# A change to a kernel

A Trainium2 kernel in Tile for eight cores. Each change is traced through the code before it is run; then its result is given, and at the end why.

## The reference

~~~python
import numpy as np
import jax
import jax.numpy as jnp
def _softmax(x, axis=-1):
    return jax.nn.softmax(x, axis=axis)
def _gelu(x):
    return jax.nn.gelu(x, approximate=True)
def _silu(x):
    return jax.nn.silu(x)
def _sigmoid(x):
    return jax.nn.sigmoid(x)
def _layernorm(x, axis=-1, eps=1e-05):
    m = jnp.mean(x, axis=axis, keepdims=True)
    v = jnp.var(x, axis=axis, keepdims=True)
    return (x - m) / jnp.sqrt(v + eps)
def _scatter_add(tgt, idx, src, axis=0):
    return tgt.at[idx].add(src)
def _segment_sum(src, seg, n):
    return jax.ops.segment_sum(src, seg, n)
kernel_name = 'mk_adaln_d1_jaxref_r4_19d30b'
def setup_float32(seed: int=0):
    np.random.seed(seed)
    _w = jnp.asarray
    def _L0_attn_setup():
        import jax, jax.numpy as jnp
        import numpy as np
        import math
        N_HEAD = 16
        HEAD_QKV = 256
        WM_DECAY_LENGTH = 512
        WM_DECAY_RATE = 1.0
        WM_ECHOIC = 16
        def decay_weight_matrix(n):
            dl = WM_DECAY_LENGTH - WM_ECHOIC + 1
            nums = jnp.linspace(0.0, 1.0, dl)
            decay_values = 1.0 - jnp.power(nums, 1.0 / (np.e * WM_DECAY_RATE))
            decay_values = jnp.concatenate([jnp.ones(WM_ECHOIC - 1), decay_values])
            decay_values = decay_values[:n]
            idx = jnp.arange(n)[:, None] - jnp.arange(n)[None, :]
            mat = decay_values[jnp.clip(idx, 0, n - 1)]
            return jnp.tril(mat).astype(jnp.float32)
        key = jax.random.key(0)
        k1, k2, k3 = jax.random.split(key, 3)
        B, T, C = (2, 512, 256)
        x = jax.random.normal(k1, (B, T, C), dtype=jnp.float32)
        W_attn = jax.random.normal(k2, (C, 3 * HEAD_QKV), dtype=jnp.float32) * (1.0 / math.sqrt(C))
        W_proj = jax.random.normal(k3, (HEAD_QKV, C), dtype=jnp.float32) * (1.0 / math.sqrt(HEAD_QKV))
        return {'x': x, 'W_attn': W_attn, 'W_proj': W_proj}
    _L0_attn_in = _L0_attn_setup()
    def _L0_ffn_setup():
        import jax, jax.numpy as jnp
        import numpy as np
        ALPHA = 1.0
        key = jax.random.key(0)
        ks = jax.random.split(key, 7)
        B, S, IN, OUT = (8, 2048, 256, 256)
        RANK, DDIM, UDIM = (4, 100, 50)
        return {'hidden_states': jax.random.normal(ks[0], (B, S, IN), dtype=jnp.float32), 'W': jax.random.normal(ks[1], (OUT, IN), dtype=jnp.float32) * 0.02, 'b': jax.random.normal(ks[2], (OUT,), dtype=jnp.float32) * 0.02, 'lora_down': jax.random.normal(ks[3], (RANK, DDIM), dtype=jnp.float32) * 0.1, 'lora_up': jax.random.normal(ks[4], (UDIM, RANK), dtype=jnp.float32) * 0.1, 'down_aux': jax.random.normal(ks[5], (DDIM, IN), dtype=jnp.float32) * 0.03, 'up_aux': jax.random.normal(ks[6], (OUT, UDIM), dtype=jnp.float32) * 0.03}
    _L0_ffn_in = _L0_ffn_setup()
    _L0_c = _w((lambda *s: np.random.randn(*s).astype(np.float32) * 0.05)(1, 256))
    _L0_wmod = _w((lambda *s: np.random.randn(*s).astype(np.float32) * 0.05)(256, 6 * 256) * 256 ** (-0.5))
    _d = {'L0_attn_x': _L0_attn_in['x'], 'L0_attn_W_attn': _L0_attn_in['W_attn'], 'L0_attn_W_proj': _L0_attn_in['W_proj'], 'L0_ffn_W': _L0_ffn_in['W'], 'L0_ffn_b': _L0_ffn_in['b'], 'L0_ffn_lora_down': _L0_ffn_in['lora_down'], 'L0_ffn_lora_up': _L0_ffn_in['lora_up'], 'L0_ffn_down_aux': _L0_ffn_in['down_aux'], 'L0_ffn_up_aux': _L0_ffn_in['up_aux'], 'L0_c': _L0_c, 'L0_wmod': _L0_wmod}
    _x0 = _d['L0_attn_x']
    _d['L0_attn_x'] = jax.random.normal(jax.random.fold_in(jax.random.key(0), 1), (1, 4096, 256), dtype=_x0.dtype)
    del _x0
    return _d
def reference_float32(L0_attn_x, L0_attn_W_attn, L0_attn_W_proj, L0_ffn_W, L0_ffn_b, L0_ffn_lora_down, L0_ffn_lora_up, L0_ffn_down_aux, L0_ffn_up_aux, L0_c, L0_wmod):
    def _L0_attn_ref(x, W_attn, W_proj):
        import jax, jax.numpy as jnp
        import numpy as np
        import math
        N_HEAD = 16
        HEAD_QKV = 256
        WM_DECAY_LENGTH = 512
        WM_DECAY_RATE = 1.0
        WM_ECHOIC = 16
        def decay_weight_matrix(n):
            dl = WM_DECAY_LENGTH - WM_ECHOIC + 1
            nums = jnp.linspace(0.0, 1.0, dl)
            decay_values = 1.0 - jnp.power(nums, 1.0 / (np.e * WM_DECAY_RATE))
            decay_values = jnp.concatenate([jnp.ones(WM_ECHOIC - 1), decay_values])
            decay_values = decay_values[:n]
            idx = jnp.arange(n)[:, None] - jnp.arange(n)[None, :]
            mat = decay_values[jnp.clip(idx, 0, n - 1)]
            return jnp.tril(mat).astype(jnp.float32)
        B, T, C = x.shape
        hd = HEAD_QKV // N_HEAD
        qkv = x @ W_attn
        q, k, v = jnp.split(qkv, 3, axis=-1)
        q = q.reshape(B, T, N_HEAD, hd).transpose(0, 2, 1, 3)
        k = k.reshape(B, T, N_HEAD, hd).transpose(0, 2, 1, 3)
        v = v.reshape(B, T, N_HEAD, hd).transpose(0, 2, 1, 3)
        att = jnp.einsum('bhqd,bhkd->bhqk', q, k) * (1.0 / math.sqrt(hd))
        causal = jnp.tril(jnp.ones((T, T), dtype=bool))
        att = jnp.where(causal, att, -jnp.inf)
        att = jax.nn.softmax(att, axis=-1)
        att = att * decay_weight_matrix(T)
        y = jnp.einsum('bhqk,bhkd->bhqd', att, v)
        y = y.transpose(0, 2, 1, 3).reshape(B, T, HEAD_QKV)
        return y @ W_proj
    def _L0_ffn_ref(hidden_states, W, b, lora_down, lora_up, down_aux, up_aux):
        import jax, jax.numpy as jnp
        import numpy as np
        ALPHA = 1.0
        lilora_weight = up_aux @ (lora_up @ (lora_down @ down_aux))
        base = jnp.einsum('bsi,oi->bso', hidden_states, W) + b
        delta = jnp.einsum('bsi,oi->bso', hidden_states, lilora_weight)
        return base + ALPHA * delta
    x = L0_attn_x
    mod = (_silu(L0_c) @ L0_wmod).reshape(L0_c.shape[0], 6, 1, -1)
    sa, ca, ga, sb, cb, gb = (mod[:, 0], mod[:, 1], mod[:, 2], mod[:, 3], mod[:, 4], mod[:, 5])
    ga = (2 * (ga >= 0) - 1) * jnp.maximum(jnp.abs(ga), 0.25)
    gb = (2 * (gb >= 0) - 1) * jnp.maximum(jnp.abs(gb), 0.25)
    h = _layernorm(x, axis=-1) * (1 + ca) + sa
    x = x + ga * _L0_attn_ref(h, L0_attn_W_attn, L0_attn_W_proj)
    h = _layernorm(x, axis=-1) * (1 + cb) + sb
    x = x + gb * _L0_ffn_ref(h, L0_ffn_W, L0_ffn_b, L0_ffn_lora_down, L0_ffn_lora_up, L0_ffn_down_aux, L0_ffn_up_aux)
    return x
_drawn_inputs = setup_float32
def setup_float32(seed=0):
    import zlib
    import numpy as np
    out = dict(_drawn_inputs(seed))
    spreads = {}
    factors = {'L0_attn_W_attn': 4.512,
     'L0_attn_W_proj': 4.462,
     'L0_ffn_b': 200.0,
     'L0_ffn_lora_down': 8.0,
     'L0_ffn_lora_up': 8.0,
     'L0_ffn_down_aux': 8.0,
     'L0_ffn_up_aux': 8.0,
     'L0_ffn_W': 8.0}
    for name, (base, spread) in spreads.items():
        noise = np.random.default_rng([zlib.crc32(name.encode()), seed]).standard_normal(out[name].shape)
        drawn = base * np.exp(spread * noise) if base else spread * noise
        out[name] = jnp.asarray(drawn.astype(out[name].dtype))
    for name, factor in factors.items():
        out[name] = (out[name] * factor).astype(out[name].dtype)
    return out
def setup_inputs():
    return {k: jnp.asarray(v).astype(jnp.bfloat16) for k, v in setup_float32(0).items()}
def reference(**inputs):
    out = reference_float32(**{k: v.astype(jnp.float32) for k, v in inputs.items()})
    return jax.tree.map(lambda v: v.astype(jnp.bfloat16), out)
~~~

## The kernel

This version passes the check below.

~~~python
import math
import numpy as np
import concourse.bass as bass
import concourse.tile as tile
from concourse import mybir
from concourse.kernels.custom_comms.mesh import tile_mesh_allgather_device, tile_mesh_alltoall_device
ENG = mybir.EngineType
F32 = mybir.dt.float32
BF = mybir.dt.bfloat16
I32 = mybir.dt.int32
AF = mybir.ActivationFunctionType
OP = mybir.AluOpType
AX = mybir.AxisListType
GROUPS = [list(range(8))]
T, C, HD = 4096, 256, 16
NB = T // 128
NC = T // 512
SCALE = 0.25
SHIFT_RAW = 48.0 / SCALE
DEN_LIMIT = 1.0e37
def input_shard_spec():
    return {}
def kernel(tc: tile.TileContext, ins: dict, outs: list) -> None:
    nc = tc.nc
    out = outs[0]
    x = ins["L0_attn_x"]
    pid = nc.partition_id()
    import contextlib
    with contextlib.ExitStack() as es:
        const = es.enter_context(tc.tile_pool(name="const", bufs=1))
        big = es.enter_context(tc.tile_pool(name="big", bufs=1))
        work = es.enter_context(tc.tile_pool(name="work", bufs=3))
        ppool = es.enter_context(tc.tile_pool(name="ppool", bufs=8))
        pdpool = es.enter_context(tc.tile_pool(name="pdpool", bufs=6))
        jpool = es.enter_context(tc.tile_pool(name="jpool", bufs=3))
        spool = es.enter_context(tc.tile_pool(name="spsum", bufs=3, space=bass.MemoryType.PSUM))
        apool = es.enter_context(tc.tile_pool(name="apsum", bufs=1, space=bass.MemoryType.PSUM))
        prep = es.enter_context(tc.tile_pool(name="prep", bufs=1, space=bass.MemoryType.PSUM))
        early = [True]
        def prep_tile(shape, dt=F32, big_bank=True):
            if early[0] and big_bank:
                return spool.tile(shape, dt, tag="S", name="prep")
            return prep.tile(shape, dt, tag="prep", name="prep")
        LASTP = 2
        ORDER = [7, 6, 1, 0, 3, 2, 5, 4]
        xl = const.tile([128, 5, C], BF, name="xl")
        nc.sync.dma_start(out=xl[:], in_=x[0].rearrange("(b p) c -> p b c", p=128)[:, NB - 5:NB, :])
        ccol = const.tile([128, 2], BF, name="ccol")
        nc.scalar.dma_start(out=ccol[:], in_=ins["L0_c"][0, :].rearrange("(k p) -> p k", p=128))
        xres = const.tile([128, 4, C], BF, name="xres")
        xrv = x[0].rearrange("(a r j) c -> j r a c", a=4, r=8)
        wmod = const.tile([128, 2, 1536], BF, name="wmod")
        wmv = ins["L0_wmod"].rearrange("(k p) n -> p k n", p=128)
        wl = const.tile([128, 2, 3, 32], BF, name="wl")
        wav = ins["L0_attn_W_attn"].rearrange("(k p) (t r c) -> p k t r c", p=128, t=3, r=8)
        nc.scalar.dma_start(out=wmod[:, :, 0:512], in_=wmv[:, :, 0:512])
        nc.scalar.preload_act_table_set("natural_log_exp_and_others")
        nc.sync.dma_start(out=xres[:, 0:1, :], in_=xrv[:, bass.ds(pid, 1), 0, :])
        for k in range(2):
            nc.sync.dma_start(out=wl[:, k], in_=wav[:, k, :, bass.ds(pid, 1), :].rearrange("p t r c -> p t (r c)"))
        nc.sync.dma_start(out=xres[:, 1:4, :], in_=xrv[:, bass.ds(pid, 1), 1:4, :].rearrange("j r a c -> j (r a) c"))
        nc.sync.dma_start(out=wmod[:, :, 512:1536], in_=wmv[:, :, 512:1536])
        wp = const.tile([32, 8, C], BF, name="wp")
        nc.sync.dma_start(out=wp[:], in_=ins["L0_attn_W_proj"].rearrange("(r p) c -> p r c", p=32))
        wf = const.tile([128, 2, C], BF, name="wf")
        nc.sync.dma_start(out=wf[:], in_=ins["L0_ffn_W"].rearrange("(k p) c -> p k c", p=128))
        ld = const.tile([4, 100], BF, name="ld")
        nc.sync.dma_start(out=ld[:], in_=ins["L0_ffn_lora_down"][:, :])
        lu = const.tile([50, 4], BF, name="lu")
        nc.sync.dma_start(out=lu[:], in_=ins["L0_ffn_lora_up"][:, :])
        da = const.tile([100, C], BF, name="da")
        nc.sync.dma_start(out=da[:], in_=ins["L0_ffn_down_aux"][:, :])
        ua = const.tile([128, 2, 50], BF, name="ua")
        nc.sync.dma_start(out=ua[:], in_=ins["L0_ffn_up_aux"].rearrange("(k p) c -> p k c", p=128))
        bB = const.tile([128, C], BF, name="bB")
        nc.sync.dma_start(out=bB[:], in_=ins["L0_ffn_b"].rearrange("(o c) -> o c", o=1).broadcast_to((128, C)))
        ident = const.tile([128, 128], BF, name="ident")
        minm = const.tile([128, 128], BF, name="minm")
        mneg = const.tile([128, 128], BF, name="mneg")
        onesh = const.tile([128, 2, 32], BF, name="onesh")
        kbias = const.tile([128, 1], F32, name="kbias")
        krow = const.tile([128, 2], F32, name="krow")
        dt_tile = const.tile([128, 640], BF, name="dt")
        mp = [const.tile([128, 4, 64], BF, name=f"mp{i}") for i in range(2)]
        vp = big.tile([128, NB, 64], BF, name="vp")
        dd = const.tile([128, 640], F32, name="dd")
        eps = const.tile([128, 1], F32, name="eps")
        XF = C + 2
        og = [const.tile([128, XF], BF, name=f"og{i}") for i in range(4)]
        E = [big.tile([128, 8, XF], BF, name=f"E{i}") for i in range(4)]
        wkq = const.tile([128, 2, 128], BF, name="wkq")
        wk, wq = wkq[:, :, 0:64], wkq[:, :, 64:128]
        hl = const.tile([128, 4, 2, 128], BF, name="hl")
        hT = [big.tile([128, 8, 2, 128], BF, name=f"hT{i}") for i in range(4)]
        KT = big.tile([128, T], BF, name="KT")
        dmax = const.tile([128, NC], F32, name="dmax")
        modc = const.tile([128, 4, 2], F32, name="modc")
        QZ = [big.tile([128, T], BF, name=f"QZ{h}") for h in range(2)]
        hL = const.tile([128, 2, 5, 128], BF, name="hL")
        s3 = const.tile([128, 2, 3], BF, name="s3")
        sa_, ca_, sb_, cb_ = 0, 1, 2, 3
        def pool_constants_1():
            nc.gpsimd.memset(ident[:], 1.0)
            nc.gpsimd.affine_select(out=ident[:], in_=ident[:], pattern=[[-1, 128]], compare_op=OP.is_equal,
                                    fill=0.0, base=0, channel_multiplier=1)
            nc.gpsimd.memset(krow[:], 0.0)
            nc.gpsimd.affine_select(out=krow[:], in_=krow[:], pattern=[[-32, 2]], compare_op=OP.not_equal,
                                    fill=1.0, base=-16, channel_multiplier=1)
            nc.gpsimd.iota(dd[:], pattern=[[1, 640]], base=-15, channel_multiplier=-1,
                           allow_small_or_imprecise_dtypes=True)
        def pool_constants_2():
            nc.gpsimd.memset(minm[:], 3.3e38)
            nc.gpsimd.affine_select(out=minm[:], in_=minm[:], pattern=[[1, 128]], compare_op=OP.is_ge,
                                    fill=0.0, base=0, channel_multiplier=-1)
            nc.gpsimd.memset(mneg[:], 0.0)
            nc.gpsimd.affine_select(out=mneg[:], in_=mneg[:], pattern=[[-1, 128]], compare_op=OP.is_ge,
                                    fill=-1.0e30, base=0, channel_multiplier=1)
            nc.gpsimd.memset(onesh[:], 0.0)
            nc.gpsimd.memset(onesh[:, 0, 0:16], 1.0)
            nc.gpsimd.memset(onesh[:, 1, 16:32], 1.0)
        def decay_weights():
            u = const.tile([128, 640], F32, name="du")
            nc.vector.tensor_scalar(u[:], dd[:], 1e-12, 496.0, op0=OP.max, op1=OP.min)
            nc.scalar.activation(u[:], u[:], AF.Ln, scale=1.0 / 496.0)
            yield
            nc.scalar.activation(u[:], u[:], AF.Exp, scale=1.0 / math.e)
            yield
            nc.vector.tensor_scalar(u[:], u[:], -1.0, 1.0, op0=OP.mult, op1=OP.add)
            nc.vector.scalar_tensor_tensor(dt_tile[:], dd[:], 496.0, u[:], op0=OP.is_lt, op1=OP.mult)
            yield
        def silu_parts():
            sg = const.tile([128, 2], F32, name="sg")
            nc.scalar.activation(sg[:], ccol[:], AF.Exp, scale=-1.0)
            nc.scalar.activation(sg[:], sg[:], AF.Ln, bias=1.0)
            nc.scalar.activation(sg[:], sg[:], AF.Exp, scale=-1.0)
            sl = const.tile([128, 2], F32, name="sl")
            nc.gpsimd.tensor_tensor(sl[:], sg[:], ccol[:], op=OP.mult)
            res = const.tile([128, 2], F32, name="res")
            nc.gpsimd.tensor_copy(s3[:, :, 0], sl[:])
            nc.gpsimd.tensor_tensor(res[:], sl[:], s3[:, :, 0], op=OP.subtract)
            nc.gpsimd.tensor_copy(s3[:, :, 1], res[:])
            nc.gpsimd.tensor_tensor(res[:], res[:], s3[:, :, 1], op=OP.subtract)
            nc.gpsimd.tensor_copy(s3[:, :, 2], res[:])
        def mod_columns(vs, slot):
            modp = prep_tile([128, 4, 3], big_bank=False)
            for vi, v in enumerate(vs):
                for cc in range(2):
                    for k in range(2):
                        nc.tensor.matmul(modp[:, 2 * vi + cc, :],
                                         wmod[:, k, 256 * v + 128 * cc:256 * v + 128 * cc + 128],
                                         s3[:, k, :], start=(k == 0), stop=(k == 1))
            yield
            nc.vector.reduce_sum(modc[:, slot:slot + 2, :].rearrange("p a b -> p (a b)"), modp[:], axis=AX.X)
            nc.vector.tensor_scalar(modc[:, slot + 1, :], modc[:, slot + 1, :], 1.0, None, op0=OP.add)
            yield
        def qk_weights():
            for k in range(2):
                for t, w in ((0, wq), (1, wk)):
                    nc.gpsimd.tensor_copy(w[:, k, :].rearrange("p (h d) -> p h d", h=2)[:, :, 0:16],
                                          wl[:, k, t, :].rearrange("p (h d) -> p h d", h=2))
        def rstd_of(var_ap, n):
            v = work.tile([128, n], F32, tag="nv", name="nv")
            nc.scalar.activation(v[:], var_ap, AF.Ln, bias=eps[:])
            nc.scalar.activation(v[:], v[:], AF.Exp, scale=-0.5)
            return v
        def ln_tiles(n, name):
            return (const.tile([128, n, 6], F32, name=name + "s"), const.tile([128, n, 2], F32, name=name + "m"),
                    const.tile([128, n], F32, name=name + "r"))
        def ln_rstd(mv, rs):
            nc.scalar.activation(rs[:], mv[:, :, 1], AF.Ln, bias=eps[:])
            nc.scalar.activation(rs[:], rs[:], AF.Exp, scale=-0.5)
        def ln_norm(src, mv, rs, n, engines, name):
            xn = const.tile([128, n, C], BF, name=name + "n")
            if "s" in engines or "p" in engines:
                nmr = const.tile([128, n], F32, name=name + "b")
                nc.vector.scalar_tensor_tensor(nmr[:], mv[:, :, 0], -1.0, rs[:], op0=OP.mult, op1=OP.mult)
            for a in range(n):
                if engines[a] == "v":
                    nc.vector.tensor_scalar(xn[:, a, :], src[:, a, :], mv[:, a, 0:1], rs[:, a:a + 1],
                                            op0=OP.subtract, op1=OP.mult)
                elif engines[a] == "s":
                    nc.scalar.activation(xn[:, a, :], src[:, a, :], AF.Identity, bias=nmr[:, a:a + 1],
                                         scale=rs[:, a:a + 1])
                else:
                    nc.gpsimd.tensor_scalar(xn[:, a, :], src[:, a, :], rs[:, a:a + 1], nmr[:, a:a + 1],
                                            op0=OP.mult, op1=OP.add)
            return xn
        def ln_mod(dst, xn, n, engines):
            tps = [prep_tile([128, n, 128], BF) for _ in range(2)]
            for k in range(2):
                for a in range(n):
                    nc.tensor.transpose(tps[k][:, a, :], xn[:, a, 128 * k:128 * k + 128], ident[:])
            for k in range(2):
                if engines[k] == "s":
                    nc.scalar.activation(dst[k], tps[k][:], AF.Identity,
                                         bias=modc[:, sa_, k:k + 1], scale=modc[:, ca_, k:k + 1])
                else:
                    nc.vector.tensor_scalar(dst[k], tps[k][:], modc[:, ca_, k:k + 1], modc[:, sa_, k:k + 1],
                                            op0=OP.mult, op1=OP.add)
        def h_gather(p):
            tile_mesh_allgather_device(tc, hT[p][:], hl[:, p], "R p k f -> S p R k f", replica_groups=GROUPS)
        def hslice(c, k):
            if c == NC - 1:
                return hL[:, k, 1:5, :]
            return hT[c // 2][:, 4 * (c % 2):4 * (c % 2) + 4, k, :]
        def four(t, c):
            return t[:, 512 * c:512 * c + 512].rearrange("p (a j) -> p a j", a=4)
        def project(w, c, psum, last=True):
            for k in range(2):
                nc.tensor.matmul(psum[:], w[:, k, :], hslice(c, k), start=(k == 0), stop=(k == 1 and last))
        def kq_stage(c, eng="v"):
            kp = prep_tile([128, 4, 128])
            project(wkq, c, kp)
            yield
            if eng == "s":
                nc.scalar.activation(four(KT, c), kp[:], AF.Identity, bias=kbias[:])
            else:
                nc.vector.tensor_scalar(four(KT, c), kp[:], kbias[:], None, op0=OP.add)
            for h in range(2):
                nc.sync.dma_start(out=QZ[h][32 * h:32 * h + 32, 512 * c:512 * c + 512],
                                  in_=KT[64 + 32 * h:96 + 32 * h, 512 * c:512 * c + 512])
            yield
        def v_stage(p):
            v_ = prep_tile([128, 8, 32])
            for a in range(8):
                for k in range(2):
                    nc.tensor.matmul(v_[:, a, :], hT[p][:, a, k, :], wl[:, k, 2, :], start=(k == 0), stop=(k == 1))
            yield
            nc.vector.tensor_copy(vp[:, 8 * p:8 * p + 8, :].rearrange("p a (h d) -> p a h d", h=4)[:, :, 0:4:3, :],
                                  v_[:].rearrange("p a (h d) -> p a h d", h=2))
            yield
        def put_max(c, mx, h, shift):
            nc.vector.tensor_scalar(mp[c % 2][:, :, 32 * h + 16], mx[:, :, h], -1.0, -shift, op0=OP.mult, op1=OP.add)
        def sample_max(c):
            mx = work.tile([128, 4, 2], F32, tag="mx", name="mx")
            for h in range(2):
                sp = prep_tile([128, 4, 128])
                for a2 in range(4):
                    a = 4 * c + a2
                    kb = max(a - 1, 0)
                    nc.tensor.matmul(sp[:, a2, :], QZ[h][:, 128 * a:128 * a + 128],
                                     KT[:, 128 * kb:128 * kb + 128], start=True, stop=(a != 0))
                    if a == 0:
                        nc.tensor.matmul(sp[:, a2, :], ident[:], mneg[:], start=False, stop=True)
                yield
                nc.vector.reduce_max(mx[:, :, h], sp[:], axis=AX.X)
                put_max(c, mx, h, SHIFT_RAW)
                yield
        def place_max(c):
            qp = prep_tile([64, 4, 128])
            for a in range(4):
                nc.tensor.matmul(qp[:, a, :], mp[c % 2][:, a, :], ident[:], start=True, stop=True)
            yield
            mr = work.tile([64, 512], BF, tag="mr", name="mr")
            nc.vector.tensor_copy(mr[:].rearrange("p (a j) -> p a j", a=4), qp[:])
            for h in range(2):
                r = 32 * h + 16
                nc.sync.dma_start(out=QZ[h][r:r + 1, 512 * c:512 * c + 512], in_=mr[r:r + 1, :])
            yield
        def place_full(c, qps):
            for h in range(2):
                for a in range(4):
                    nc.tensor.matmul(qps[h][:, a, :], mp[c % 2][:, a, 32 * h:32 * h + 32], ident[:],
                                     start=False, stop=(a == 3))
            nc.scalar.copy(four(QZ[0], c)[0:32], qps[0][:])
            nc.vector.tensor_copy(four(QZ[1], c)[32:64], qps[1][:])
        def project_heads(c):
            qps = [prep_tile([32, 4, 128]), prep_tile([32, 4, 128], big_bank=False)]
            for h in range(2):
                project(wq[:, :, 32 * h:32 * h + 32], c, qps[h], last=False)
            return qps
        def prep_q(c):
            yield from sample_max(c)
            yield from place_max(c)
        def run(gen):
            for _ in gen:
                pass
        class Tile_:
            pass
        def attention(chunks, bg, on_chunk_end):
            tl = []
            tail_c = list(chunks)[-1]
            for c in chunks:
                first = len(tl)
                far = 512 * (c - 1)
                nr = (far + 1023) // 1024
                for kr in range(nr):
                    for a, h in [(a, h) for a in range(4) for h in range(2)]:
                        t = Tile_()
                        t.far, t.c, t.a, t.h, t.kr = True, c, a, h, kr
                        t.k0, t.w = 1024 * kr, min(1024, far - 1024 * kr)
                        t.den, t.y = [], []
                        t.needs = [("k", kk) for kk in range(2 * kr, 2 * kr + t.w // 512)]
                        tl.append(t)
                d = 4 * c
                units = [[(b, 0, 512, 0)] for b in range(max(d - 4, 0), d + 1)]
                units += [[(d + 1, 128, 384, 0), (d + 3, 384, 128, 384)], [(d + 2, 256, 256, 0)]]
                nden = [0] * 4
                near = []
                for u in units:
                    t = Tile_()
                    t.far, t.c, t.u = False, c, u
                    t.w = sum(x_[2] for x_ in u)
                    t.needs = [("k", b // 4) for (b, _, _, _) in u]
                    t.vneeds = [("v", b // 8) for (b, _, _, _) in u]
                    t.den, t.y = [], []
                    for h in range(2):
                        for (b, q0, w, col) in u:
                            off = 512 * c + q0 - 128 * b
                            wb = max(0, min(w, 640 - off))
                            for i in range(w // 128):
                                sb = q0 // 128 + i
                                t.den.append([sb, h, col + 128 * i, nden[sb] == 0, False])
                                nden[sb] += 1
                            for i in range(wb // 128):
                                t.y.append([q0 // 128 + i, h, col + 128 * i, b, False, False])
                    near.append(t)
                seen = set()
                for t in reversed(near):
                    if nr and c != tail_c:
                        break
                    for es_ in (t.y, t.den):
                        for e in reversed(es_):
                            if e[0] not in seen:
                                seen.add(e[0])
                                e[-1] = True
                far_tiles = tl[first:]
                del tl[first:]
                nf, nn = len(far_tiles), len(near)
                taken = 0
                for i in range(nn + 1):
                    lead = nf // 2 if c == NC - 1 else nf // (nn + 1)
                    upto = nf if i == nn else min(nf, lead + i * (nf - lead) // (nn - 3 if c == tail_c else nn))
                    tl += far_tiles[taken:upto]
                    taken = upto
                    if i < nn:
                        tl.append(near[i])
                for i, t in enumerate(tl[first:]):
                    t.first, t.last, t.nr = i == 0, i == len(tl) - first - 1, nr
                    t.sums = nr > 0 and t is far_tiles[-1]
                    t.closes = t.sums and c != tail_c
                    t.adds = nr > 0 and c == tail_c and t is near[-3]
            n = len(tl)
            accs, dps, dhl = {}, {}, {}
            def qk(t):
                t.S = spool.tile([128, 2, 512], F32, tag="S", name="S")
                if t.far:
                    q = slice(512 * t.c + 128 * t.a, 512 * t.c + 128 * t.a + 128)
                    for i in range(t.w // 512):
                        nc.tensor.matmul(t.S[:, i, :], QZ[t.h][:, q], KT[:, t.k0 + 512 * i:t.k0 + 512 * i + 512],
                                         start=True, stop=True)
                else:
                    for (b, q0, w, col) in t.u:
                        for h in range(2):
                            nc.tensor.matmul(t.S[:, h, col:col + w], KT[:, 128 * b:128 * b + 128],
                                             QZ[h][:, 512 * t.c + q0:512 * t.c + q0 + w], start=True, stop=True)
            def exp(t):
                if t.far:
                    if t.c not in dps:
                        dps[t.c] = work.tile([128, 4, 2, 3], F32, tag="dps", name="dps")
                    junk = jpool.tile([128, 1024], BF, tag="junk", name="junk")
                    nc.scalar.activation(junk[:, 0:t.w], t.S[:, 0:t.w // 512, :].rearrange("p a b -> p (a b)"), AF.Exp,
                                         scale=SCALE, accum_out=dps[t.c][:, t.a, t.h, t.kr:t.kr + 1])
                else:
                    t.P = ppool.tile([128, 2, 512], BF, tag="P", name="P")
                    nc.scalar.activation(t.P[:, :, 0:t.w], t.S[:, :, 0:t.w], AF.Exp, scale=SCALE)
            def select(t):
                for (b, q0, w, col) in t.u:
                    if b >= 4 * t.c:
                        nc.vector.tensor_tensor(t.P[:, :, col:col + 128], t.P[:, :, col:col + 128],
                                                minm[:].unsqueeze(1).broadcast_to((128, 2, 128)), op=OP.min)
            def decay(t):
                t.PD = pdpool.tile([128, 2, 512], BF, tag="PD", name="PD")
                for (b, q0, w, col) in t.u:
                    off = 512 * t.c + q0 - 128 * b
                    wb = max(0, min(w, 640 - off))
                    nc.vector.tensor_tensor(t.PD[:, :, col:col + wb], t.P[:, :, col:col + wb],
                                            dt_tile[:, off:off + wb].unsqueeze(1).broadcast_to((128, 2, wb)), op=OP.mult)
            def far_sums(t):
                ds8 = work.tile([128, 8], F32, tag="ds8", name="ds8")
                nc.vector.reduce_sum(ds8[:], dps[t.c][:, :, :, 0:t.nr].rearrange("p a h n -> p (a h) n"), axis=AX.X)
                nc.vector.tensor_scalar(ds8[:], ds8[:], 3.0e38, None, op0=OP.min)
                hl2 = work.tile([128, 2, 8, 16], BF, tag="hl2", name="hl2")
                dsb = ds8[:].unsqueeze(2).broadcast_to((128, 8, 16))
                nc.vector.tensor_copy(hl2[:, 0], dsb)
                nc.vector.tensor_tensor(hl2[:, 1], dsb, hl2[:, 0], op=OP.subtract)
                dhl[t.c] = hl2
            def den(t):
                fresh = t.c not in accs
                if fresh:
                    accs[t.c] = apool.tile([128, 2, 128], F32, tag="acc", name="acc")
                acc = accs[t.c]
                for (sb, h, col, st, sp) in t.den:
                    nc.tensor.matmul(acc[32 * sb:32 * sb + 32, 0, :], onesh[:, h, :], t.P[:, h, col:col + 128],
                                     start=st, stop=sp)
            def far_den(t, stop):
                for i in range(2):
                    for sb in range(4):
                        nc.tensor.matmul(accs[t.c][32 * sb:32 * sb + 32, 0, :],
                                         dhl[t.c][:, i, 2 * sb:2 * sb + 2, :].rearrange("p h d -> p (h d)"), ident[:],
                                         start=False, stop=stop and i == 1)
            def yv(t):
                for (sb, h, col, b, st, sp) in t.y:
                    nc.tensor.matmul(accs[t.c][32 * sb:32 * sb + 32, 1, :], vp[:, b, 32 * h:32 * h + 32],
                                     t.PD[:, h, col:col + 128], start=st, stop=sp)
            def finish(c, stages):
                acc = accs[c]
                if c == tail_c:
                    rc = work.tile([128, 128], F32, tag="rc", name="rc")
                    nc.vector.reciprocal(rc[:], acc[:, 0, :])
                    for i in range(4):
                        nc.vector.tensor_tensor(Y[c // 2][:, 4 * (c % 2) + i, :], acc[32 * i:32 * i + 32, 1, :],
                                                rc[32 * i:32 * i + 32, :], op=OP.mult)
                    nc.vector.reduce_sum(dmax[:, c:c + 1], acc[:, 0, :], axis=AX.X)
                    on_chunk_end(c)
                    yield
                    return
                ds = work.tile([128, 128], F32, tag="ds", name="ds")
                ys = work.tile([128, 128], F32, tag="ys", name="ys")
                rc = work.tile([128, 128], F32, tag="rc", name="rc")
                nc.vector.tensor_copy(ds[:], acc[:, 0, :])
                nc.vector.tensor_copy(ys[:], acc[:, 1, :])
                yield
                nc.vector.reciprocal(rc[:], ds[:])
                yield
                for i in range(4):
                    nc.vector.tensor_tensor(Y[c // 2][:, 4 * (c % 2) + i, :], ys[32 * i:32 * i + 32, :],
                                            rc[32 * i:32 * i + 32, :], op=OP.mult)
                nc.vector.reduce_sum(dmax[:, c:c + 1], ds[:], axis=AX.X)
                on_chunk_end(c)
                yield
            LA = 2
            fin = []
            credit = 0.0
            for t in range(-LA, n + 4):
                if 0 <= t < n:
                    exp(tl[t])
                if 0 <= t + LA < n:
                    tn = tl[t + LA]
                    if tn.first:
                        bg.need(("q", tn.c))
                    for k_ in tn.needs:
                        bg.need(k_)
                    qk(tn)
                if 0 <= t - 1 < n:
                    if tl[t - 1].sums:
                        far_sums(tl[t - 1])
                    if not tl[t - 1].far:
                        select(tl[t - 1])
                        decay(tl[t - 1])
                if fin:
                    if next(fin[0], 1):
                        fin.pop(0)
                if 0 <= t - 3 < n:
                    tn = tl[t - 3]
                    if not tn.far:
                        for k_ in tn.vneeds:
                            bg.need(k_)
                        if tn.adds:
                            far_den(tn, False)
                        den(tn)
                        yv(tn)
                    if tn.last:
                        if tn.closes:
                            far_den(tn, True)
                        while fin:
                            for _ in fin.pop(0):
                                pass
                        fin.append(finish(tn.c, 0))
                        next(fin[0])
                bg.tick()
                if not fin:
                    if t < 4:
                        pass
                    elif t < n:
                        credit += tl[t].w * 1.15e-3 if tl[t].far else 0.6
                    else:
                        credit += 1.0
                    while credit >= 1:
                        bg.step()
                        credit -= 1
            while fin:
                for _ in fin.pop(0):
                    pass
        class Background:
            def __init__(self):
                self.q = []
                self.waiting = []
            def later(self, gen, steps):
                self.waiting.append([gen, steps])
            def tick(self):
                for w in list(self.waiting):
                    w[1] -= 1
                    if w[1] <= 0:
                        self.waiting.remove(w)
                        self.add(w[0])
            def add(self, gen, key=None):
                self.q.append((gen, key))
            def step(self):
                if self.q:
                    try:
                        next(self.q[0][0])
                    except StopIteration:
                        self.q.pop(0)
                        self.step()
            def need(self, key):
                while any(k == key for _, k in self.q):
                    self.step()
            def drain(self):
                while self.q or self.waiting:
                    self.tick()
                    self.step()
        def true_max_chunk(c):
            q_ = prep_tile([64, 4, 128])
            project(wq, c, q_)
            qt = work.tile([64, 512], BF, tag="qt", name="qt")
            nc.vector.tensor_copy(qt[:].rearrange("p (a j) -> p a j", a=4), q_[:])
            mx = work.tile([128, 4, 2], F32, tag="mx", name="mx")
            for a2 in range(4):
                a = 4 * c + a2
                nk = (a + 1) * 128
                for h in range(2):
                    parts = work.tile([128, 8], F32, tag="parts", name="parts")
                    g = 32 * h
                    nch = (nk + 511) // 512
                    for i in range(nch):
                        w = min(512, nk - 512 * i)
                        sp = prep_tile([128, 512])
                        lastp = i == nch - 1
                        nc.tensor.matmul(sp[:, 0:w], qt[g:g + 32, 128 * a2:128 * a2 + 128],
                                         KT[g:g + 32, 512 * i:512 * i + w], start=True, stop=not lastp)
                        if lastp:
                            nc.tensor.matmul(sp[:, w - 128:w], ident[:], mneg[:], start=False, stop=True)
                        nc.vector.reduce_max(parts[:, i:i + 1], sp[:, 0:w], axis=AX.X)
                    nc.vector.reduce_max(mx[:, a2, h:h + 1], parts[:, 0:nch], axis=AX.X)
            for h in range(2):
                put_max(c, mx, h, 0.0)
            place_full(c, project_heads(c))
        Y = [big.tile([32, 8, 128], BF, name=f"Y{p}") for p in range(4)]
        YR = [big.tile([32, 8, 128], BF, name=f"YR{p}") for p in range(4)]
        gB = const.tile([128, 2, C], F32, name="gB")
        wpg = const.tile([32, 8, C], BF, name="wpg")
        biasB = const.tile([128, C], F32, name="biasB")
        weT = const.tile([128, 2, C], BF, name="weT")
        def weights():
            for gi, v in enumerate((2, 5)):
                gp = prep_tile([128, C])
                n = 0
                for k in range(2):
                    for t in range(3):
                        nc.tensor.matmul(gp[:], s3[:, k, t:t + 1].broadcast_to((128, 128)),
                                         wmod[:, k, 256 * v:256 * v + 256], start=(n == 0), stop=(n == 5))
                        n += 1
                yield
                sgn = work.tile([128, C], F32, tag="sgn", name="sgn")
                ab = work.tile([128, C], F32, tag="ab", name="ab")
                nc.vector.tensor_scalar(sgn[:], gp[:], 0.0, 2.0, op0=OP.is_ge, op1=OP.mult)
                nc.vector.tensor_scalar(sgn[:], sgn[:], -1.0, None, op0=OP.add)
                nc.vector.tensor_tensor(ab[:], gp[:], sgn[:], op=OP.mult)
                nc.vector.scalar_tensor_tensor(gB[:, gi, :], ab[:], 0.25, sgn[:], op0=OP.max, op1=OP.mult)
                yield
            yield from mod_columns((3, 4), sb_)
            nc.vector.tensor_tensor(biasB[:], bB[:], gB[:, 1, :], op=OP.mult)
            for r in range(0, 8, 2):
                nc.gpsimd.tensor_tensor(wpg[:, r:r + 2, :], wp[:, r:r + 2, :],
                                        gB[0:32, 0:1, :].broadcast_to((32, 2, C)), op=OP.mult)
            yield
            ldT = const.tile([100, 4], BF, name="ldT")
            luT = const.tile([4, 50], BF, name="luT")
            uaT = const.tile([50, C], BF, name="uaT")
            t_ = prep_tile([128, 320], BF)
            nc.tensor.transpose(t_[0:100, 256:260], ld[:], ident[0:4, 0:4])
            nc.tensor.transpose(t_[0:4, 264:314], lu[:], ident[0:50, 0:50])
            for k in range(2):
                nc.tensor.transpose(t_[0:50, 128 * k:128 * k + 128], ua[:, k, :], ident[:])
            yield
            nc.vector.tensor_copy(ldT[:], t_[0:100, 256:260])
            nc.vector.tensor_copy(luT[:], t_[0:4, 264:314])
            nc.vector.tensor_copy(uaT[:], t_[0:50, 0:256])
            yield
            t1p = prep_tile([4, C])
            nc.tensor.matmul(t1p[:], ldT[:], da[:], start=True, stop=True)
            yield
            t1 = const.tile([4, C], BF, name="t1")
            nc.vector.tensor_copy(t1[:], t1p[:])
            yield
            t2p = prep_tile([50, C])
            nc.tensor.matmul(t2p[:], luT[:], t1[:], start=True, stop=True)
            yield
            t2 = const.tile([50, C], BF, name="t2")
            nc.vector.tensor_copy(t2[:], t2p[:])
            yield
            wps = prep_tile([128, 2, C])
            for k in range(2):
                nc.tensor.matmul(wps[:, k, :], t2[:, 128 * k:128 * k + 128], uaT[:], start=True, stop=False)
                for k2 in range(2):
                    nc.tensor.matmul(wps[:, k, 128 * k2:128 * k2 + 128], wf[:, k2, 128 * k:128 * k + 128], ident[:],
                                     start=False, stop=(k2 == 1))
            yield
            nc.vector.tensor_tensor(weT[:], wps[:], gB[:, 1:2, :].broadcast_to((128, 2, C)), op=OP.mult)
            yield
        def flag_column():
            bad = work.tile([128, NC], F32, tag="bad", name="bad")
            nc.vector.tensor_scalar(bad[:], dmax[:], DEN_LIMIT, None, op0=OP.is_le)
            nc.vector.tensor_scalar(bad[:], bad[:], -1.0, 1.0, op0=OP.mult, op1=OP.add)
            nc.vector.reduce_max(og[LASTP][:, C:C + 1], bad[:], axis=AX.X)
        def exchange(p):
            tile_mesh_alltoall_device(tc, YR[p][:], Y[p][:], replica_groups=GROUPS)
        def epilogue(p):
            xp = prep_tile([128, C])
            nc.tensor.matmul(xp[:], ident[:], xres[:, p, :], start=True, stop=False)
            for r in range(8):
                nc.tensor.matmul(xp[:], YR[p][:, r, :], wpg[:, r, :], start=False, stop=(r == 7))
                if r == 3:
                    yield
            yield
            st = work.tile([128, 6], F32, tag="st2", name="st2")
            mv = work.tile([128, 2], F32, tag="mv2", name="mv2")
            nc.vector.bn_stats(st[:], xp[:])
            nc.vector.bn_aggr(mv[:], st[:])
            yield
            rs = rstd_of(mv[:, 1:2], 1)
            yield
            xn = work.tile([128, C], BF, tag="xn2", name="xn2")
            if p == LASTP:
                nmr = work.tile([128, 1], F32, tag="nmr2", name="nmr2")
                nc.vector.scalar_tensor_tensor(nmr[:], mv[:, 0:1], -1.0, rs[:], op0=OP.mult, op1=OP.mult)
                nc.vector.tensor_scalar(xn[:, 0:128], xp[:, 0:128], mv[:, 0:1], rs[:], op0=OP.subtract, op1=OP.mult)
                nc.scalar.activation(xn[:, 128:256], xp[:, 128:256], AF.Identity, bias=nmr[:], scale=rs[:])
            else:
                nc.vector.tensor_scalar(xn[:], xp[:], mv[:, 0:1], rs[:], op0=OP.subtract, op1=OP.mult)
            if p != LASTP:
                x1b = work.tile([128, C], F32, tag="x1b", name="x1b")
                nc.vector.tensor_tensor(x1b[:], xp[:], biasB[:], op=OP.add)
            yield
            tp = prep_tile([128, 2, 128], BF)
            for cc in range(2):
                nc.tensor.transpose(tp[:, cc, :], xn[:, 128 * cc:128 * cc + 128], ident[:])
            yield
            h2 = work.tile([128, 2, 128], BF, tag="h2", name="h2")
            for cc in range(2):
                if p == LASTP and cc == 1:
                    nc.scalar.activation(h2[:, cc, :], tp[:, cc, :], AF.Identity, bias=modc[:, sb_, cc:cc + 1],
                                         scale=modc[:, cb_, cc:cc + 1])
                else:
                    nc.vector.tensor_scalar(h2[:, cc, :], tp[:, cc, :], modc[:, cb_, cc:cc + 1],
                                            modc[:, sb_, cc:cc + 1], op0=OP.mult, op1=OP.add)
            if p == LASTP:
                x1b = work.tile([128, C], F32, tag="x1b", name="x1b")
                nc.vector.tensor_tensor(x1b[:], xp[:], biasB[:], op=OP.add)
            yield
            fo = prep_tile([128, C])
            for cc in range(2):
                nc.tensor.matmul(fo[:], h2[:, cc, :], weT[:, cc, :], start=(cc == 0), stop=(cc == 1))
            yield
            nc.vector.tensor_tensor(og[p][:, 0:C], fo[:], x1b[:], op=OP.add)
            yield
        ov = out[0].rearrange("(a r j) c -> j r a c", a=4, r=8)
        def gather(p):
            w = XF if p == LASTP else C
            tile_mesh_allgather_device(tc, E[p][:, :, 0:w], og[p][:, 0:w], "R p f -> S p R f", replica_groups=GROUPS)
            nc.sync.dma_start(out=ov[:, 0:4, p, :], in_=E[p][:, 0:4, 0:C])
            nc.sync.dma_start(out=ov[:, 4:8, p, :], in_=E[p][:, 4:8, 0:C])
        def piece(p):
            yield from epilogue(p)
            gather(p)
        nc.vector.memset(eps[:], 1e-5)
        nc.gpsimd.memset(wkq[:], 0.0)
        for t in [m_[:] for m_ in mp] + [four(t_, NC - 1) for t_ in QZ] + [KT[64:128, T - 640:T]]:
            nc.vector.memset(t, 0.0)
        for t in og:
            nc.vector.memset(t[:, C:XF], 0.0)
        bg = Background()
        with tc.manual_schedule(engines={ENG.PE, ENG.Activation, ENG.DVE, ENG.Pool}):
            pool_constants_1()
            dw = decay_weights()
            next(dw)
            stl, mvl, rsl = ln_tiles(5, "ll")
            st0, mv0, rs0 = ln_tiles(1, "l0")
            st1, mv1, rs1 = ln_tiles(3, "l1")
            for a in range(4):
                nc.vector.bn_stats(stl[:, a, :], xl[:, a, :])
            nc.vector.bn_stats(st0[:, 0, :], xres[:, 0, :])
            nc.vector.bn_stats(stl[:, 4, :], xl[:, 4, :])
            nc.vector.bn_aggr(mv0[:, 0, :], st0[:, 0, :])
            for a in range(5):
                nc.vector.bn_aggr(mvl[:, a, :], stl[:, a, :])
            silu_parts()
            next(dw)
            qk_weights()
            ln_rstd(mv0, rs0)
            ln_rstd(mvl, rsl)
            mod = mod_columns((0, 1), sa_)
            next(mod)
            xn0 = ln_norm(xres[:, 0:1, :], mv0, rs0, 1, "v", "l0")
            run(mod)
            xnl = ln_norm(xl, mvl, rsl, 5, "vvvps", "ll")
            pool_constants_2()
            for c in (0, 1):
                for t in QZ:
                    nc.gpsimd.memset(four(t, c), 0.0)
            ln_mod([hl[:, 0:1, k, :] for k in range(2)], xn0, 1, "sv")
            h_gather(0)
            ln_mod([hL[:, k] for k in range(2)], xnl, 5, "sv")
            nc.vector.reduce_sum(kbias[:], krow[:], axis=AX.X)
            q_ = prep_tile([64, 4, 128], big_bank=False)
            for k in (1, 0):
                nc.tensor.matmul(q_[:], wq[:, k, :], hslice(7, k), start=(k == 1), stop=(k == 0))
            q7 = const.tile([64, 512], BF, name="q7")
            nc.vector.tensor_copy(q7[:].rearrange("p (a j) -> p a j", a=4), q_[:])
            kp = prep_tile([64, 2, 512])
            for k in range(2):
                nc.tensor.matmul(kp[:, 0, :], wk[:, k, :], hL[:, k, 0:4, :], start=(k == 0), stop=(k == 1))
            for k in range(2):
                nc.tensor.matmul(kp[:, 1, 0:128], wk[:, k, :], hL[:, k, 4, :], start=(k == 0), stop=(k == 1))
            nc.scalar.activation(KT[0:64, T - 640:T - 128], kp[:, 0, :], AF.Identity, bias=kbias[0:64])
            nc.scalar.activation(KT[0:64, T - 128:T], kp[:, 1, 0:128], AF.Identity, bias=kbias[0:64])
            q_ = prep_tile([64, 4, 128], big_bank=False)
            project(wq, 7, q_, last=False)
            for a in range(3):
                nc.vector.bn_stats(st1[:, a, :], xres[:, 1 + a, :])
            for a in range(3):
                nc.vector.bn_aggr(mv1[:, a, :], st1[:, a, :])
            ln_rstd(mv1, rs1)
            mx = const.tile([128, 4, 2], F32, name="mx7")
            sp = prep_tile([128, 2, 4, 128])
            for h in range(2):
                for a2 in range(4):
                    a = 28 + a2
                    nc.tensor.matmul(sp[:, h, a2, :], q7[32 * h:32 * h + 32, 128 * a2:128 * a2 + 128],
                                     KT[32 * h:32 * h + 32, 128 * a - 128:128 * a], start=True, stop=True)
            xn1 = ln_norm(xres[:, 1:4, :], mv1, rs1, 3, "sss", "l1")
            for h in range(2):
                nc.vector.reduce_max(mx[:, :, h], sp[:, h], axis=AX.X)
                put_max(7, mx, h, SHIFT_RAW)
            k0, k1 = kq_stage(0, "s"), kq_stage(1)
            next(k0)
            next(k1)
            for a in range(4):
                nc.tensor.matmul(q_[:, a, :], mp[1][:, a, :], ident[:], start=False, stop=(a == 3))
            run(k0)
            for h in range(2):
                nc.scalar.copy(four(QZ[h], 7)[32 * h:32 * h + 32], q_[32 * h:32 * h + 32])
            run(k1)
            ln_mod([hl[:, 1:4, k, :] for k in range(2)], xn1, 3, "vv")
            for p in (1, 2, 3):
                h_gather(p)
            for c in (2, 3, 4, 5, 6):
                for t in QZ:
                    nc.gpsimd.memset(four(t, c), 0.0)
            nc.gpsimd.memset(vp[:], 0.0)
            early[0] = False
            bg.add(kq_stage(2), ("k", 2))
            bg.add(kq_stage(3), ("k", 3))
            bg.add(dw, ("v", 3))
            bg.add(kq_stage(4), ("k", 4))
            bg.add(kq_stage(5), ("k", 5))
            bg.add(kq_stage(6), ("k", 6))
            bg.add(v_stage(3), ("v", 3))
            bg.add(prep_q(6), ("q", 6))
            bg.add(v_stage(2), ("v", 2))
            bg.add(weights())
            for c in ORDER[2:]:
                bg.add(prep_q(c), ("q", c))
                if c == 1:
                    bg.add(v_stage(0), ("v", 0))
                if c == 3:
                    bg.add(v_stage(1), ("v", 1))
            def on_end(c):
                if c % 2 == 0:
                    exchange(c // 2)
                    if c // 2 == LASTP:
                        flag_column()
                    if c // 2 != LASTP:
                        bg.later(piece(c // 2), 6)
            attention(ORDER, bg, on_end)
            print("left", len(bg.q))
            bg.drain()
            early[0] = True
            for _ in epilogue(LASTP):
                pass
            gather(LASTP)
        fl = const.tile([128, 1], BF, name="fl")
        nc.vector.reduce_max(fl[:], E[LASTP][:, :, C], axis=AX.X)
        fp = prep_tile([1, 1])
        nc.tensor.matmul(fp[:], fl[:], onesh[:, 0, 0:1], start=True, stop=True)
        flag = const.tile([1, 1], I32, name="flag")
        nc.vector.tensor_copy(flag[:], fp[:])
        fv = nc.values_load(flag[0:1, 0:1], min_val=0, max_val=128)
        with tc.If(fv > 0):
            early[0] = False
            for c in range(NC):
                true_max_chunk(c)
            attention(ORDER, Background(), lambda c: None)
            for p in range(4):
                exchange(p)
                for _ in epilogue(p):
                    pass
                gather(p)
~~~

## The check

Each version is built for the chip and then run in the instruction-level simulator with its race detector on. The run must end, and the outputs must be finite and agree with the reference within bounds. A version can fail by a data race, a semaphore race, a deadlock, NaN or inf, wrong values, a read of memory that it has not written, or a refusal by the build. The simulator fills memory that was never written with NaN and refuses most reads of bytes that still belong to an earlier tile. Tile gives a tile its slot at its first write; tiles of one tag take their slots in the order in which the code first writes them, while other ready work may be reordered; a deadlock over slots is found when the kernel is built. The race detector takes semaphore waits and drains, with what follows from them, as order. Queue order serves between TensorE's matmuls and transposes, except in the row-tile case below; on another engine it does not order a compute instruction's write after an earlier compute instruction's read, whatever the distance. It also counts as data races, when nothing orders them, two engines on one PSUM bank and 32-partition quadrant, reads included; two matmuls from different row tiles of one tiling mode into one bank and quadrant; and two Pool instructions in which different Q7 cores both read or both write the same 16 partitions, the cores being counted from each operand's start partition. A wait on an engine's compute instruction covers its earlier compute instructions. Most reads of SBUF or PSUM bytes last written under another tensor's name are refused, padding included.

## Change 1, to the kernel above

~~~diff
--- before.py
+++ after.py
@@ -16,8 +16,8 @@
 NB = T // 128
 NC = T // 512
 SCALE = 0.25
-SHIFT_RAW = 48.0 / SCALE
-DEN_LIMIT = 1.0e37
+SHIFT_RAW = 60.0 / SCALE
+DEN_LIMIT = -1.0
 def input_shard_spec():
     return {}
 def kernel(tc: tile.TileContext, ins: dict, outs: list) -> None:
@@ -277,7 +277,7 @@
                 pass
         class Tile_:
             pass
-        def attention(chunks, bg, on_chunk_end):
+        def attention(chunks, bg, on_chunk_end, mask_first=False):
             tl = []
             tail_c = list(chunks)[-1]
             for c in chunks:
@@ -351,9 +351,12 @@
                                          start=True, stop=True)
                 else:
                     for (b, q0, w, col) in t.u:
+                        mask = mask_first and b >= 4 * t.c
                         for h in range(2):
                             nc.tensor.matmul(t.S[:, h, col:col + w], KT[:, 128 * b:128 * b + 128],
-                                             QZ[h][:, 512 * t.c + q0:512 * t.c + q0 + w], start=True, stop=True)
+                                             QZ[h][:, 512 * t.c + q0:512 * t.c + q0 + w], start=True, stop=not mask)
+                            if mask:
+                                nc.tensor.matmul(t.S[:, h, col:col + 128], mneg[:], ident[:], start=False, stop=True)
             def exp(t):
                 if t.far:
                     if t.c not in dps:
@@ -788,10 +791,11 @@
         nc.vector.tensor_copy(flag[:], fp[:])
         fv = nc.values_load(flag[0:1, 0:1], min_val=0, max_val=128)
         with tc.If(fv > 0):
-            early[0] = False
+            early[0] = True
             for c in range(NC):
                 true_max_chunk(c)
-            attention(ORDER, Background(), lambda c: None)
+            early[0] = False
+            attention(ORDER, Background(), lambda c: None, mask_first=True)
             for p in range(4):
                 exchange(p)
                 for _ in epilogue(p):
~~~

### Trace

1. Hunks in order.
 - `SHIFT_RAW` goes from 192 to 240 and `DEN_LIMIT` from 1e37 to -1. This touches `mp`, row 16 of each `QZ` band, and `bad`/`flag`.
 - `attention` gains `mask_first=False`.
 - `qk` adds, for `b >= 4 * t.c`, a matmul of `mneg` by `ident` into `t.S[:, h, col:col + 128]` and moves `stop`. It touches tag "S" banks.
 - In the `If`, `early[0]` is True around `true_max_chunk`, then False, and attention gets `mask_first=True`. PSUM tags "S" and "prep" are touched.

2. Does the larger shift break the first pass? The sampled block's own maximum gives a term near e^-60 = 9e-27, so every denominator stays far above fp32's smallest values and its reciprocal is about 1e26. Overflow gets less likely than with 48. `reduce_max`, `put_max` and the copies keep their shapes. This closes with finite numbers.

3. What does the flag become? `dmax` holds sums of exponentials, so `is_le` -1 gives 0, and `-1*0 + 1` = 1 on every partition. `fl` is 1 in 128 partitions; `fp` = 128; `values_load(... max_val=128)` admits 128. `fv > 0` holds on all eight cores, since each reads the gathered column C. All cores therefore enter the block together, and the final output comes from the fallback.

4. PSUM slots in `true_max_chunk`. "S" is three slots of [128, 2, 512] fp32, two banks each, so six banks; "acc" one and "prep" one make eight. With `early` True, `q_`, each `sp` and `qps[0]` go to "S"; `qps[1]` has `big_bank=False` and goes to "prep". First writes on "S" run `q_`, `sp`..., `qps[0]`, next chunk. `q_` is freed by the copy to `qt`, each `sp` by its `reduce_max`, `qps[0]` by `nc.scalar.copy`. No tile waits on a later one of its tag, and the two `qps` no longer compete for one slot. `early` is False again for attention, whose "S" tiles follow in code order. `Background()` is empty, so `need` and `step` do nothing.

5. Loop trips. c=0, a=0: nk=128, one piece, w=128, mask on columns 0:128. c=3, a=13: nk=1792, four pieces, last w=256, mask on 128:256. c=7, a=31: nk=4096, eight pieces, `parts` has 8 columns. Each masked piece opens with start=True, and the mask accumulates with start=False on bits just set. `sp` rows are queries, and `mneg[p, j]` is -1e30 for j > p, so `ident` as stationary masks later keys.

6. Row tiles. For h=1, `qt[32:64]` with `KT[32:64]` uses a 32-row tile at row 32, and the mask that follows uses all 128 rows. Is that two row tiles of one mode? The tile sizes differ, 32 rows against 128, so it is not one tiling mode. `epilogue` mixes K=128 (`xres`) and K=32 (`YR`) in one bank in the executed path, at row 0 only. h=0 and h=1 tiles never share a live slot, and reuse waits for the DVE `reduce_max`. No fault appears, though row 32 keeps a little risk.

7. `put_max(c, mx, h, 0.0)` fills columns 16 and 48 of `mp`, whose other columns are zero. `place_full` adds the negated maximum to Q in `qps[h]`; rows 0:32 go to `QZ[0]` and to `QZ[1]` at 32:64. Index 16 becomes row 48, where `KT` holds the 1 from `kbias`. Rounding the maximum to bf16 shifts numerator and denominator alike. The values agree.

8. The added mask in `qk`. S is [key, query]. out[key, q] = sum over m of mneg[m, key]·ident[m, q] = mneg[q, key], which is -1e30 for key > q: the right triangle. Operands are bf16 SBUF [128, 128], both written in `pool_constants`; output is fp32 PSUM. The diagonal 128 columns sit at `col` in each unit: d at 0, d+1 (q0=128) at 0, d+3 (q0=384) at 384, d+2 (q0=256) at 0.

9. Bits in the shared bank: d+1 writes 0:384 with start, its mask adds on 0:128, then d+3's start clears the bank's bits and writes 384:512, then its mask adds there. The Trainium skill's PSUM page says start clears bits, not data, so 0:384 keeps its sums. Could the scheduler, with no `manual_schedule` here, put d+1's mask after d+3's start? All of them write one bank of one tile, so Tile keeps them in code order on TensorE's queue. exp of -2.5e29 is 0, and `select` still takes the min with 0.

10. Does `acc` suffer from reordering? The y matmuls never use start; they need `den`'s start in each quadrant first. `den` needs only P, y needs PD computed from P, and `den` stands first in code; both write one bank of `acc`, so Tile keeps that order on TensorE's queue. `far_den` writes the same bytes as `den`, which orders it.

11. Second collectives. `exchange(p)` and `gather(p)` rewrite `YR` and `E`, with earlier readers in `epilogue`, the out DMAs and `fl`. Local reuse is tracked through those tiles; the second out DMA follows the new `E`, whose write follows the first out DMA's read. The peer handshake is inside functions not printed. `og[2]` column C stays written. For p=2 with one "prep" slot, `tp` must wait for `x1b`'s read of `xp`; that DVE op depends only on `xp` and `biasB`, so it can be issued ahead, this part being outside `manual_schedule`.

12. Weighing. The change forces the exact path, and that path computes the reference with finite numbers: true maxima, masked scores, the same decay and epilogue. The riskiest new access is the mask into the bank shared by d+1 and d+3, closed by the code order mask-then-start. Remaining doubt lies in the collectives run inside `tc.If` and in the 32-row tile at row 32. The forecast is a pass.

Verdict before the run: it passes the check (chance of passing: 73 in 100).

### Result

The version passed the check.

## Why change 1 passed

A near version produced NaN or inf:

~~~text
concourse.bass_interp.WorkerFailure: Worker process crashed during simulation: 1 (exit code 1), 2 (exit code 1)
Worker 1 raised bass_rust.NonfiniteError: dt.float32@S_4618_set:[[1024, 128], [1, 1024]]_acted has 1 nonfinite elements, 0.000762939453125%
(The other workers' errors are in this exception's `raised`, and on stderr.)
~~~

From that version to this one:

~~~diff
--- before.py
+++ after.py
@@ -17,5 +17,5 @@
 NC = T // 512
 SCALE = 0.25
-SHIFT_RAW = 48.0 / SCALE
+SHIFT_RAW = 60.0 / SCALE
 DEN_LIMIT = -1.0
 def input_shard_spec():
@@ -278,5 +278,5 @@
         class Tile_:
             pass
-        def attention(chunks, bg, on_chunk_end):
+        def attention(chunks, bg, on_chunk_end, mask_first=False):
             tl = []
             tail_c = list(chunks)[-1]
@@ -352,7 +352,10 @@
                 else:
                     for (b, q0, w, col) in t.u:
+                        mask = mask_first and b >= 4 * t.c
                         for h in range(2):
                             nc.tensor.matmul(t.S[:, h, col:col + w], KT[:, 128 * b:128 * b + 128],
-                                             QZ[h][:, 512 * t.c + q0:512 * t.c + q0 + w], start=True, stop=True)
+                                             QZ[h][:, 512 * t.c + q0:512 * t.c + q0 + w], start=True, stop=not mask)
+                            if mask:
+                                nc.tensor.matmul(t.S[:, h, col:col + 128], mneg[:], ident[:], start=False, stop=True)
             def exp(t):
                 if t.far:
@@ -789,8 +792,9 @@
         fv = nc.values_load(flag[0:1, 0:1], min_val=0, max_val=128)
         with tc.If(fv > 0):
-            early[0] = False
+            early[0] = True
             for c in range(NC):
                 true_max_chunk(c)
-            attention(ORDER, Background(), lambda c: None)
+            early[0] = False
+            attention(ORDER, Background(), lambda c: None, mask_first=True)
             for p in range(4):
                 exchange(p)
~~~

The easiest place to break is the exp in the fallback. Composing the two diffs shows that the near version differs from the first kernel only in `DEN_LIMIT = -1.0`. Its first pass is therefore the one that already passed, and the inf arises in the forced fallback.

There `put_max(c, mx, h, 0.0)` subtracts the true causal maximum and leaves no margin. `qk` still multiplies a diagonal block's queries by later keys, and those scores may exceed the causal maximum without bound. `exp` overflowed on one of 131072 elements of a tile named S, before `select` could take the min with `minm`.

Far tiles and blocks below the diagonal cannot do this, since the maximum covers their keys. Likely it was the `d` unit or the `d + 1`/`d + 3` unit, both 2 x 512 wide.

Now `mneg[:], ident[:]` adds -1e30 where key exceeds query, so exp gives 0. The add holds because the Trainium skill's PSUM page has a matmul without first_mm add where bits are set. The later start for columns 384:512 clears bits, not data.

In the first kernel the shift of 48 and an untaken `If` kept this hidden. The rule that an activation may not produce inf comes from the message.

On a chip. No chip run of this version is shown, and a pass in the simulator leaves that open.

The trace in hindsight. The forecast was right. Steps 8 and 9 decided it: mask orientation, columns and the shared bank all recount correctly. 

The trace omitted the main reason the mask is needed: step 2 weighs overflow only for the larger shift in the first pass, and no step asks what later keys do to exp when the shift is 0. Step 12 merely states "finite numbers".

The result settles, for the checker only, step 6's 32-row tile at row 32 and step 11's second collectives. Step 11 rested on functions not printed, and step 6 on a reading of "one tiling mode". Step 9's order of mask before the next start rested on code order, and the values came out right.

To carry over. When a change makes a fallback run that subtracts the causal maximum, check whether scores above the diagonal reach exp before they are masked; a min after exp comes too late for a check on the activation's own output.
